# Phase hand-over, zeroing, node statistics and table summing in a GNN message-passing kernel

A Trainium2 kernel in raw Bass, reviewed for correctness before it was run.

## The reference

~~~python
import numpy as np
import jax
import jax.numpy as jnp
def _softmax(x, axis=-1):
    return jax.nn.softmax(x, axis=axis)
def _gelu(x):
    return jax.nn.gelu(x, approximate=True)
def _silu(x):
    return jax.nn.silu(x)
def _sigmoid(x):
    return jax.nn.sigmoid(x)
def _layernorm(x, axis=-1, eps=1e-05):
    m = jnp.mean(x, axis=axis, keepdims=True)
    v = jnp.var(x, axis=axis, keepdims=True)
    return (x - m) / jnp.sqrt(v + eps)
def _scatter_add(tgt, idx, src, axis=0):
    return tgt.at[idx].add(src)
def _segment_sum(src, seg, n):
    return jax.ops.segment_sum(src, seg, n)
kernel_name = 'mk_gnn_preln_d1_gnn_r8_4bba0d'
def setup_inputs(seed: int=0):
    np.random.seed(seed)
    _w = jnp.asarray
    def _rec_inputs():
        import jax
        import jax.numpy as jnp
        _gk = jax.random.key(seed)
        x = -0.000202 + 1 * jax.random.normal(jax.random.fold_in(_gk, 1), (12500, 128), jnp.float32)
        src = jax.random.randint(jax.random.fold_in(_gk, 2), (400000,), 0, 12500, jnp.int32)
        dst = jnp.minimum((12500 * jax.random.uniform(jax.random.fold_in(_gk, 3), (400000,)) ** 2.0).astype(jnp.int32), 99999)
        _o = jnp.argsort(dst, stable=True)
        src = src[_o]
        dst = dst[_o]
        edge_attr_20 = jax.random.uniform(jax.random.fold_in(_gk, 12), (400000, 20), jnp.float32, 0.0, 1)
        edge_weight = jax.random.uniform(jax.random.fold_in(_gk, 13), (400000,), jnp.float32, 0.0, 0.999998)
        return (x, src, dst, edge_attr_20, edge_weight)
    x, src, dst, edge_attr_20, edge_weight = _rec_inputs()
    def _L0_gnn_setup():
        import jax, jax.numpy as jnp
        import numpy as np
        from jax.scipy.special import erf
        N_NODES = 6250
        N_EDGES = 100000
        N_BASIS = 128
        N_RBF = 20
        N_FILT = 128
        def smu(x, alpha=0.01, mu=2.5):
            return ((1 + alpha) * x + (1 - alpha) * x * erf(mu * (1 - alpha) * x)) / 2
        key = jax.random.key(seed)
        ks = jax.random.split(key, 16)
        x = jax.random.normal(ks[0], (N_NODES, N_BASIS), dtype=jnp.float32)
        f_ij = jax.random.uniform(ks[1], (N_EDGES, N_RBF), dtype=jnp.float32)
        rcut_ij = jax.random.uniform(ks[2], (N_EDGES,), dtype=jnp.float32)
        idx_i = jnp.sort(jax.random.randint(ks[3], (N_EDGES,), 0, N_NODES))
        idx_j = jax.random.randint(ks[4], (N_EDGES,), 0, N_NODES)
        s = lambda n: 1.0 / np.sqrt(n)
        W_in2f = jax.random.normal(ks[5], (N_FILT, N_BASIS), dtype=jnp.float32) * s(N_BASIS)
        W_f1 = jax.random.normal(ks[6], (N_FILT, N_RBF), dtype=jnp.float32) * s(N_RBF)
        b_f1 = jnp.zeros((N_FILT,), jnp.float32)
        W_f2 = jax.random.normal(ks[7], (N_FILT, N_FILT), dtype=jnp.float32) * s(N_FILT)
        b_f2 = jnp.zeros((N_FILT,), jnp.float32)
        W_o1 = jax.random.normal(ks[8], (N_BASIS, N_FILT), dtype=jnp.float32) * s(N_FILT)
        b_o1 = jnp.zeros((N_BASIS,), jnp.float32)
        W_o2 = jax.random.normal(ks[9], (N_BASIS, N_BASIS), dtype=jnp.float32) * s(N_BASIS)
        b_o2 = jnp.zeros((N_BASIS,), jnp.float32)
        return dict(x=x, f_ij=f_ij, rcut_ij=rcut_ij, idx_i=idx_i, idx_j=idx_j, W_in2f=W_in2f, W_f1=W_f1, b_f1=b_f1, W_f2=W_f2, b_f2=b_f2, W_o1=W_o1, b_o1=b_o1, W_o2=W_o2, b_o2=b_o2)
    _L0_gnn_all = _L0_gnn_setup()
    _L0_gnn_in = {k: v for k, v in _L0_gnn_all.items() if k in ('W_in2f', 'W_f1', 'b_f1', 'W_f2', 'b_f2', 'W_o1', 'b_o1', 'W_o2', 'b_o2')}
    del _L0_gnn_all
    return {'x': x, 'src': src, 'dst': dst, 'edge_attr_20': edge_attr_20, 'edge_weight': edge_weight, 'L0_gnn_W_in2f': _L0_gnn_in['W_in2f'], 'L0_gnn_W_f1': _L0_gnn_in['W_f1'], 'L0_gnn_b_f1': _L0_gnn_in['b_f1'], 'L0_gnn_W_f2': _L0_gnn_in['W_f2'], 'L0_gnn_b_f2': _L0_gnn_in['b_f2'], 'L0_gnn_W_o1': _L0_gnn_in['W_o1'], 'L0_gnn_b_o1': _L0_gnn_in['b_o1'], 'L0_gnn_W_o2': _L0_gnn_in['W_o2'], 'L0_gnn_b_o2': _L0_gnn_in['b_o2']}
def reference(x, src, dst, edge_attr_20, edge_weight, L0_gnn_W_in2f, L0_gnn_W_f1, L0_gnn_b_f1, L0_gnn_W_f2, L0_gnn_b_f2, L0_gnn_W_o1, L0_gnn_b_o1, L0_gnn_W_o2, L0_gnn_b_o2):
    import jax
    import jax.numpy as jnp
    def _L0_gnn_ref(x, f_ij, rcut_ij, idx_i, idx_j, W_in2f, W_f1, b_f1, W_f2, b_f2, W_o1, b_o1, W_o2, b_o2):
        import jax, jax.numpy as jnp
        import numpy as np
        from jax.scipy.special import erf
        N_NODES = 6250
        N_EDGES = 100000
        N_BASIS = 128
        N_RBF = 20
        N_FILT = 128
        def smu(x, alpha=0.01, mu=2.5):
            return ((1 + alpha) * x + (1 - alpha) * x * erf(mu * (1 - alpha) * x)) / 2
        h = x @ W_in2f.T
        Wij = smu(f_ij @ W_f1.T + b_f1) @ W_f2.T + b_f2
        Wij = Wij * rcut_ij[:, None]
        x_ij = h[idx_j] * Wij
        agg = jax.ops.segment_sum(x_ij, idx_i, num_segments=h.shape[0])
        out = smu(agg @ W_o1.T + b_o1) @ W_o2.T + b_o2
        return out
    h = jnp.maximum(_layernorm(x, axis=-1), 0.0)
    x = x + _L0_gnn_ref(h, edge_attr_20, edge_weight, src, dst, L0_gnn_W_in2f, L0_gnn_W_f1, L0_gnn_b_f1, L0_gnn_W_f2, L0_gnn_b_f2, L0_gnn_W_o1, L0_gnn_b_o1, L0_gnn_W_o2, L0_gnn_b_o2)
    return x
_drawn_inputs = setup_inputs
def setup_inputs(seed=0):
    import zlib
    import numpy as np
    out = dict(_drawn_inputs(seed))
    spreads = {'L0_gnn_b_f1': (0.0, 0.1),
     'L0_gnn_b_f2': (0.0, 0.1),
     'L0_gnn_b_o1': (0.0, 0.1),
     'L0_gnn_b_o2': (0.0, 0.1)}
    factors = {}
    for name, (base, spread) in spreads.items():
        noise = np.random.default_rng([zlib.crc32(name.encode()), seed]).standard_normal(out[name].shape)
        drawn = base * np.exp(spread * noise) if base else spread * noise
        out[name] = jnp.asarray(drawn.astype(out[name].dtype))
    for name, factor in factors.items():
        out[name] = (out[name] * factor).astype(out[name].dtype)
    return out
~~~

## The kernel before

This version passed the check below.

Parts that the change does not touch are left out, as marked.

~~~python
import numpy as np
import concourse.bass as bass
from concourse import mybir
from contextlib import ExitStack
F32, BF16, I32, U16 = mybir.dt.float32, mybir.dt.bfloat16, mybir.dt.int32, mybir.dt.uint16
ALU = mybir.AluOpType
ACT = mybir.ActivationFunctionType
AX = mybir.AxisListType
LANES = 128
TILES_U = 4
UNIT = LANES * TILES_U
UNITS_P = 2
PAIR = UNIT * UNITS_P
TILES_P = TILES_U * UNITS_P
BODY = 4
DEEP = 4
TABLES = 6
FIRST_TABLES = 4
AHEAD_TABLES = 2
PARTS = 3
WINDOW = LANES
BANK = 512
NODE_P = 112
NODE_G = 4
GROUP = NODE_G * NODE_P
SMU_S = 2.5 * 0.99 * 2 ** 0.5
SMU_W = 0.99 / SMU_S
SMU_L = 0.01 / SMU_W
EPS = 1e-5
class Count:
    def __init__(self, base, per_iter=0, i=None):
        self.base, self.per_iter, self.i = base, per_iter, i
    def value(self, times=1, plus=0):
        fixed = self.base * times + plus
        return fixed if self.i is None else self.i * (self.per_iter * times) + fixed
    def over(self, ways):
        return Count(self.base // ways, self.per_iter // ways, self.i)
def wait_for(eng, sem, at, times=1, plus=0):
    v = at.value(times, plus)
    if at.i is None and v <= 0:
        return
    eng.wait_ge(sem, v)
def build(nc, n_nodes, n_edges, F, R, t):
    n_units = n_edges // UNIT
    n_pairs = n_units // UNITS_P
    n_tiles = n_edges // LANES
    n_iter = n_units // BODY
    rows_l = -(-n_nodes // (NODE_P * BODY * NODE_G)) * BODY * NODE_G
    n_groups = rows_l // NODE_G
    n_pad = NODE_P * rows_l
    full_lanes, last_rows = divmod(n_nodes, rows_l)
    spray = full_lanes // 16 * 16
    t_rows = rows_l + -(-LANES // NODE_P)
    dump = n_pad
    zero_n = next(n for n in range(min((2 * TILES_P - 2) * PARTS // 2, DEEP * NODE_G * PARTS // 2), 0, -1) if t_rows % n == 0)
    zero_parts = t_rows // zero_n
    late_passes = zero_parts * (TABLES - FIRST_TABLES) // 2
    pass_pairs = int(np.lcm(2, TABLES // np.gcd(TABLES, TILES_P)))
    few_pairs = next(n for n in range(2 * late_passes + 3, n_pairs, 2) if (n_pairs - 1 - n) % pass_pairs == 0)
    DVE_TABLES = TABLES * 3 // 4
    SEG_PAIRS = 4
    seg_lanes = n_pairs // SEG_PAIRS
    SEG = SEG_PAIRS * PAIR
    h3 = nc.dram_tensor("h3", [n_pad, PARTS * F], BF16, kind="Internal")
    tables = [nc.dram_tensor(f"sum_table{k}", [t_rows * NODE_P, F], F32, kind="Internal") for k in range(TABLES)]
    ends16 = nc.dram_tensor("ends16", [2, n_edges], U16, kind="Internal")
    win_dram = nc.dram_tensor("win_dram", [1, 2, n_pairs], I32, kind="Internal")
    ctx = ExitStack()
    with ctx:
        def sb(name, shape, dt=F32, stack=ctx):
            return stack.enter_context(nc.sbuf_tensor(name, shape, dt))
        def ps(name, shape, dt=F32):
            return ctx.enter_context(nc.psum_tensor(name, shape, dt))
        def sem(name):
            return ctx.enter_context(nc.semaphore(name))
# ... lines 76 to 85 left out
        w_f2 = sb("w_f2", [F, F])
        w_o1 = sb("w_o1", [F, F])
        w_o2 = sb("w_o2", [F, F])
        B_F2, B_O1, B_O2, BIASES = 0, 1, 2, 3
        bias = sb("bias", [1, PARTS, BIASES, F])
        bias_part = sb("bias_part", [1, PARTS, BIASES, F], BF16)
        bias_rows = sb("bias_rows", [LANES, BIASES, TILES_U, F], BF16)
        x_all = sb("x_all", [NODE_P, rows_l, F])
        mean_var = sb("mean_var", [NODE_P, rows_l, 2])
        stats = sb("stats", [NODE_P, 2, NODE_G, 6])
        mean_var_g = sb("mean_var_g", [NODE_P, 2, NODE_G, 2])
        rstd = sb("rstd", [NODE_P, rows_l])
        shift = sb("shift", [NODE_P, rows_l])
        hn = sb("hn", [NODE_P, 2, NODE_G, F])
        hT = sb("hT", [F, 2, NODE_G, NODE_P])
        h_rest = sb("h_rest", [NODE_P, 2, NODE_G, F])
        h_parts = sb("h_parts", [NODE_P, DEEP, NODE_G, PARTS, F], BF16)
        win_first = sb("win_first", [1, 2, n_pairs], I32)
        win_row = sb("win_row", [LANES, n_pairs])
        win_i = sb("win_i", [LANES, n_pairs], I32)
# ... lines 106 to 109 left out
        SRC, WEIGHT, DUMP = 0, 1, 2
# ... lines 111 to 115 left out
        FT = F + 1
        msg = sb("msg", [LANES, 2, TILES_U, FT])
        with ExitStack() as phase_c_only:
            tab_in = sb("tab_in", [NODE_P, DEEP, TABLES, NODE_G, F], F32, phase_c_only)
        meta = sb("meta", [LANES, 2, n_tiles])
        win = sb("win", [LANES, 2, TILES_P, PARTS * F], BF16)
# ... lines 122 to 163 left out
        s_dst = [sem(f"s_dst{q}") for q in range(2)]
        s_scat = [sem(f"s_scat{k}") for k in range(TABLES)]
        s_z, s_gelu, s_smu, s_w, s_pick, s_ph, s_hg, s_msg, s_same, s_y, s_idx, s_ysb, s_rot = (
            sem(n) for n in ("s_z", "s_gelu", "s_smu", "s_w", "s_pick", "s_ph", "s_hg", "s_msg", "s_same", "s_y",
                             "s_idx", "s_ysb", "s_rot"))
        s_metap = sem("s_metap")
        s_tie = sem("s_tie")
        s_go = sem("s_go")
        s_tab = [sem(f"s_tab{b}") for b in range(DEEP)]
        s_tab2 = [sem(f"s_tab2{b}") for b in range(DEEP)]
        s_out = sem("s_out")
        s_sum, s_aT, s_aTs, s_u, s_oe, s_os, s_om, s_of = (
            sem(n) for n in ("s_sum", "s_aT", "s_aTs", "s_u", "s_oe", "s_os", "s_om", "s_of"))
        N_LD = 7
        late_zeros = h_parts[:, :, :, :, :].rearrange("p d n s f -> p (d n s f)").bitcast(F32)[:, 0:zero_n * F].rearrange(
            "p (n f) -> p n f", f=F)
        window_slot = [0, TILES_P - 1]
        first_adds = [few_pairs * TILES_P // FIRST_TABLES if k < FIRST_TABLES else 0 for k in range(TABLES)]
        adds_to = [first_adds[k] + ((n_pairs - few_pairs) * TILES_P - k - 1) // TABLES + 1 for k in range(TABLES)]
        x_rows = t["x"][0:full_lanes * rows_l, :].rearrange("(p n) f -> p n f", n=rows_l)
        out_rows = t["out"][0:full_lanes * rows_l, :].rearrange("(p n) f -> p n f", n=rows_l)
        h3_view = h3[:, :].rearrange("(p n) f -> p n f", p=NODE_P)
        tab_view = [tb[0:n_pad, :].rearrange("(p n) f -> p n f", p=NODE_P) for tb in tables]
        lots = [(0, spray), (spray, full_lanes)]
        def loop(eng, step, n, lag):
            peeled = 1 if lag < 3 else 2
            for c in range(BODY * peeled):
                step(Step(None, c, 0, n))
            with eng.Fori(peeled, n // BODY) as i:
                for c in range(BODY):
                    step(Step(i, c, 0, n))
            for c in range(lag):
                step(Step(None, c, n, n))
        class Step:
            def __init__(self, i, c, base, n):
                self.i, self.c, self.base, self.n = i, c, base, n
            def has(self, back):
                return self.i is not None or 0 <= self.base + self.c - back < self.n
            def at(self, back=0):
                return Count(self.base + self.c - back, BODY if self.i is not None else 0, self.i)
            def pair(self, back=0):
                return Count((self.base + self.c - back) // 2, 2 if self.i is not None else 0, self.i)
            def q(self, back=0):
                return (self.c - back) // 2 % 2
            def v(self, back=0):
                return (self.c - back) % 2
            def deep(self, back=0):
                return (self.c - back) % DEEP
        block = ctx.enter_context(nc.Block())
        def either(eng, program):
            eng.wait_ge(s_flag, 1)
            anywhere = eng.value_load(general[0:1, 0:1], min_val=0, max_val=1)
            with eng.If(anywhere):
                program(True)
            with eng.Else():
                program(False)
        @block.sync
        def _(sp):
            for n_lot, (lo, hi) in enumerate(lots):
                if n_lot == 1:
                    sp.wait_ge(s_zeros, 1)
                sp.dma_start(x_all[lo:hi, :, :], x_rows[lo:hi, :, :]).then_inc(s_x, 16)
            sp.dma_start(x_all[full_lanes:full_lanes + 1, 0:last_rows, :],
                         t["x"][full_lanes * rows_l:n_nodes, :].rearrange("(p n) f -> p n f", p=1)).then_inc(s_x, 16)
            for dst, src in ((w_in[:, :], t["w_inT"]), (w_f2[:, :], t["w_f2T"]),
                             (w_o1[:, :], t["w_o1T"]), (w_o2[:, :], t["w_o2T"]),
                             (bias[0:1, 0, :, :], t["biases"])):
                sp.dma_start(dst, src).then_inc(s_ld, 16)
            sp.wait_ge(s_pool, 1)
            sp.dma_start(w_f1[0:R, :], t["w_f1T"]).then_inc(s_ld, 16)
            sp.dma_start(w_f1[R:R + 1, :], t["b_f1"]).then_inc(s_ld, 16)
# ... lines 235 to 240 left out
            sp.wait_ge(s_parts, 1)
            sp.wait_ge(s_pool, 2)
            for part in range(PARTS):
                for one in range(BIASES):
                    sp.dma_start(bias_rows[part:part + 1, one, :, :],
                                 bias_part[0:1, part, one, :].unsqueeze(1).to_broadcast([1, TILES_U, F])).then_inc(s_moved, 16)
            for e in range(2):
                sp.wait_ge(s_u16, e + 1)
                sp.dma_start(ends16[e, :].rearrange("(p e) -> p e", e=SEG), seg_u[:, e, :]).then_inc(s_e16, 16)
            def store_h(st):
                wait_for(sp, s_h2, st.at(), 1, 1)
                sp.sem_inc(s_carry, 1)
                sp.dma_start(h3_view[:, bass.ds(st.at().value() * NODE_G, NODE_G), :],
                             h_parts[:, st.deep(), :, :, :].rearrange("p n s f -> p n (s f)")).then_inc(s_hst[st.deep()], 16)
            loop(sp, store_h, n_groups, 0)
            sp.wait_ge(s_e16, 32)
            for b in range(DEEP):
                sp.wait_ge(s_hst[b], 16 * (n_groups // DEEP))
            sp.wait_ge(s_pool, 6)
            sp.wait_ge(s_zeros, 3)
            def phase_b(anywhere):
                def load_pair(p, q):
                    wait_for(sp, s_z, p, 2, -2)
                    sp.sem_inc(s_carry, 1)
                    sp.dma_start(attr[0:R, q, :], t["attrT"][:, bass.ds(p.value() * PAIR, PAIR)]).then_inc(s_attr[q], 16)
                    wait_for(sp, s_same, p, 2, -2)
                    sp.sem_inc(s_carry, 1)
                    sp.dma_start(ends[:, q, :, :],
                                 ends16[:, bass.ds(p.value() * PAIR, PAIR)].unsqueeze(0).to_broadcast([LANES, 2, PAIR])
                                 ).then_inc(s_ends[q], 16)
                    if anywhere:
                        wait_for(sp, s_win[q], p.over(2), 16 * TILES_P)
                        sp.sem_inc(s_carry, 1)
                        sp.dma_start(dst_p[:, q, :], t["dst_col"][:, bass.ds(p.value() * TILES_P, TILES_P)]).then_inc(s_dst[q], 16)
                    else:
                        first = sp.value_load(win_first[0:1, 0, bass.ds(p.value(), 1)], min_val=0, max_val=n_pad - WINDOW)
                        wait_for(sp, s_ph, p, 2, -2)
                        sp.sem_inc(s_carry, 1)
                        sp.dma_start(win[:, q, window_slot[q], :], h3[bass.ds(first, WINDOW), :]).then_inc(s_win[q], 16)
                for q in range(2):
                    load_pair(Count(q), q)
                ends_of = [1 + n * zero_parts for n in range((TABLES - FIRST_TABLES) // 2 + 1)] + [n_iter]
                for n, (lo, hi) in enumerate(zip(ends_of, ends_of[1:])):
                    with sp.Fori(lo, hi) as i:
                        for q in range(2):
                            load_pair(Count(q, 2, i), q)
                            k = FIRST_TABLES + 2 * n + q
                            if k < TABLES:
                                part = bass.ds((i - lo) * zero_n, zero_n)
                                sp.dma_start(tables[k][:, :].rearrange("(p n) f -> p n f", p=NODE_P)[:, part, :], late_zeros
                                             ).then_inc(s_zero[k], 16)
            either(sp, phase_b)
            for k in range(TABLES):
                sp.wait_ge(s_scat[k], 16 * adds_to[k])
            def node_loads(st):
                wait_for(sp, s_aT, st.at(), 1, 1 - DEEP)
                sp.sem_inc(s_carry, 1)
                for k in range(TABLES // 2):
                    sp.dma_start(tab_in[:, st.deep(), k, :, :],
                                 tab_view[k][:, bass.ds(st.at().value() * NODE_G, NODE_G), :]).then_inc(s_tab[st.deep()], 16)
            loop(sp, node_loads, n_groups, 0)
            sp.wait_ge(s_out, 16 * (len(lots) * n_groups // 2 + 1))
        @block.gpsimd
        def _(pool):
            pool.memset(w_f1[:, :], 0.0).then_inc(s_pool, 1)
            pool.memset(bias_rows[:, :, :, :], 0.0).then_inc(s_pool, 1)
            pool.memset(ones_bf[:, :], 1.0)
            pool.iota(lane[:, :], pattern=[[0, 1]], base=0, channel_multiplier=1,
                      allow_small_or_imprecise_dtypes=True)
            pool.memset(ident[:, :], 0.0)
            pool.memset(ident_bf[:, :], 0.0).then_inc(s_pool, 1)
            pool.wait_ge(s_pool, 3)
            for m in (ident, ident_bf):
                pool.affine_select(out=m[:, :], in_=m[:, :], compare_op=ALU.not_equal, fill=1.0, base=0,
                                   pattern=[[-1, LANES]], channel_multiplier=1).then_inc(s_pool, 1)
            zeros = win[0:NODE_P, :, :, :].rearrange("p q k f -> p (q k f)").bitcast(F32)[:, PARTS * F // 2:PARTS * F // 2 + zero_n * F]
            pool.wait_ge(s_zeros, 2)
            pool.wait_ge(s_x, 16 * 3)
            for k, tb in enumerate(tables[:AHEAD_TABLES]):
                pool.dma_start(tb[:, :].rearrange("(p a n) f -> p a (n f)", p=NODE_P, n=zero_n),
                               zeros.unsqueeze(1).to_broadcast([NODE_P, t_rows // zero_n, zero_n * F])).then_inc(s_zero[k], 16)
            for e in range(2):
                pool.wait_ge(s_seg[e], 16)
                pool.tensor_copy(seg_u[:, e, :], seg_i[:, e, :]).then_inc(s_u16, 1)
            pool.memset(attr[:, :, :], 1.0).then_inc(s_pool, 1)
            with pool.Fori(0, zero_parts) as part:
                pool.wait_ge(s_hn, part * (n_groups // zero_parts) + 1)
                pool.sem_inc(s_go, 1)
                for k in range(AHEAD_TABLES, FIRST_TABLES):
                    pool.dma_start(tables[k][:, :].rearrange("(p n) f -> p n f", p=NODE_P)[:, bass.ds(part * zero_n, zero_n), :],
                                   zeros.rearrange("p (n f) -> p n f", f=F)).then_inc(s_zero[k], 16)
            def phase_b(anywhere):
                def gather(p, q):
                    wait_for(pool, s_dst[q], p.over(2), 16, 16)
                    wait_for(pool, s_ph, p, 2, -2)
                    pool.sem_inc(s_go, 1)
                    for k in range(TILES_P):
                        pool.indirect_dma_start(out=win[:, q, k, :], out_offset=None, in_=h3[:, :],
                                                in_offset=bass.IndirectOffsetOnAxis(ap=dst_p[:, q, k:k + 1], axis=0),
                                                ).then_inc(s_win[q], 16)
                def scatter(p, q, adds):
                    for v in range(UNITS_P):
                        wait_for(pool, s_idx, p, 2, v + 1)
                        wait_for(pool, s_ysb, p, 2, v + 1)
                        for k in range(v * TILES_U, (v + 1) * TILES_U):
                            table, before = adds(k)
                            wait_for(pool, s_scat[table], before, 16)
                            pool.sem_inc(s_rot if k % TILES_U == TILES_U - 1 else s_go, 1)
                            pool.indirect_dma_start(out=tables[table][:, :],
                                                    out_offset=bass.IndirectOffsetOnAxis(ap=row_idx[:, q, k:k + 1], axis=0),
                                                    in_=y_sb[:, q, k, :], in_offset=None,
                                                    compute_op=ALU.add).then_inc(s_scat[table], 16)
                def first_pair(i, c, more=True):
                    p = Count(c, 2, i)
                    if anywhere and more:
                        gather(Count(c + 1, 2, i), (c + 1) % 2)
                    scatter(p, c % 2, lambda k: (k % FIRST_TABLES, Count(2 * c + k // FIRST_TABLES, 4, i)))
                def later_pairs(i, count=pass_pairs, base=few_pairs):
                    for c in range(count):
                        def adds(k):
                            tile = (base - few_pairs + c) * TILES_P + k
                            table = tile % TABLES
                            return table, Count(first_adds[table] + tile // TABLES, pass_pairs * TILES_P // TABLES, i)
                        q = (base + c) % 2
                        if anywhere and base + c + 1 < n_pairs:
                            gather(Count(base + c + 1, pass_pairs, i), 1 - q)
                        scatter(Count(base + c, pass_pairs, i), q, adds)
                for k in range(FIRST_TABLES):
                    pool.wait_ge(s_zero[k], 16 if k < AHEAD_TABLES else 16 * zero_parts)
                if anywhere:
                    for b in range(DEEP):
                        pool.wait_ge(s_hst[b], 16 * (n_groups // DEEP))
                    gather(Count(0), 0)
                    gather(Count(1), 1)
                first_pair(None, 0, more=False)
                with pool.Fori(1, few_pairs // 2 + 1) as i:
                    first_pair(i, -1)
                    first_pair(i, 0)
                for k in range(FIRST_TABLES, TABLES):
                    pool.wait_ge(s_zero[k], 16 * zero_parts)
                later_pairs(None)
                with pool.Fori(1, (n_pairs - 1 - few_pairs) // pass_pairs) as i:
                    later_pairs(i)
                later_pairs(None, 1, n_pairs - 1)
            either(pool, phase_b)
            for k in range(TABLES):
                pool.wait_ge(s_scat[k], 16 * adds_to[k])
            def node_loads(st):
                wait_for(pool, s_aT, st.at(), 1, 1 - DEEP)
                pool.sem_inc(s_go, 1)
                for k in range(TABLES // 2, TABLES):
                    pool.dma_start(tab_in[:, st.deep(), k, :, :],
                                   tab_view[k][:, bass.ds(st.at().value() * NODE_G, NODE_G), :]).then_inc(s_tab2[st.deep()], 16)
            loop(pool, node_loads, n_groups, 0)
        @block.scalar
        def _(act):
            act.dma_start(seg_i[:, 1, :], t["dst_seg"]).then_inc(s_seg[1], 16)
            act.wait_ge(s_x, 16 * 3)
            act.dma_start(seg_i[:, 0, :], t["src_seg"]).then_inc(s_seg[0], 16)
            act.dma_start(meta[:, SRC, :].bitcast(I32), t["src_col"]).then_inc(s_meta, 16)
            act.dma_start(meta[:, WEIGHT, :], t["weight_col"]).then_inc(s_meta, 16)
            act.wait_ge(s_mv, n_groups)
            act.activation(rstd[:, :], mean_var[:, :, 1], ACT.Sqrt, bias=eps[0:NODE_P, :]).then_inc(s_sqrt, 1)
            act.wait_ge(s_shift, 1)
            def normalize(g, b):
                wait_for(act, s_hT, g, 1, -1)
                for k in range(NODE_G):
                    n = bass.ds(g.value(NODE_G, k), 1)
                    last = act.activation(hn[:, b, k, :], x_all[:, n, :].rearrange("p a f -> p (a f)"),
                                          ACT.Relu, bias=shift[:, n], scale=rstd[:, n])
                last.then_inc(s_hn, 1)
            def first_part(g, b, deep):
                wait_for(act, s_hm, g, 1, 1)
                wait_for(act, s_hst[deep], g.over(DEEP), 16)
                act.copy(h_parts[:, deep, :, 0, :], p_w[b][0:NODE_P, :, :]).then_inc(s_h0, 1)
            def second_part(g, b, deep):
                wait_for(act, s_hr, g, 1, 1)
                act.copy(h_parts[:, deep, :, 1, :], h_rest[:, b, :, :]).then_inc(s_h1, 1)
            def phase_a(st):
                if st.has(0):
# ... lines 421 to 438 left out
            def rows_out(n, q, v):
                wait_for(act, s_idx, n, 1, 1)
                wait_for(act, s_rot, n, 1, -1)
                act.copy(y_sb[:, q, v * TILES_U:(v + 1) * TILES_U, :], p_y[v][:, :, 0:F]).then_inc(s_ysb, 1)
            def step(st):
                if st.has(0):
                    gelu_of(st.at(), st.v())
# ... lines 446 to 459 left out
            def node_stores(g):
# ... lines 461 to 463 left out
                for lo, hi in lots:
                    act.dma_start(out_rows[lo:hi, rows, :], x_all[lo:hi, rows, :]).then_inc(s_out, 16)
            def phase_c(st):
                if st.has(2):
# ... lines 468 to 473 left out
            act.dma_start(t["out"][full_lanes * rows_l:n_nodes, :].rearrange("(p n) f -> p n f", p=1),
                          x_all[full_lanes:full_lanes + 1, 0:last_rows, :]).then_inc(s_out, 16)
        @block.vector
        def _(dve):
            n_red = [0]
            def link(ins):
                ins.then_inc(s_red, 1)
                n_red[0] += 1
                dve.wait_ge(s_red, n_red[0])
            dve.memset(x_all[full_lanes // 32 * 32:, last_rows:, :], 0.0).then_inc(s_zeros, 1)
            dve.memset(win[:, :, :, :], 0.0).then_inc(s_zeros, 1)
            dve.memset(eps[:, :], EPS)
            dve.wait_ge(s_seg[1], 16)
            pairs_of = seg_i[:, 1, :].rearrange("p (a e) -> p a e", e=PAIR)
            dve.tensor_reduce(seg_min[:, 0, :], pairs_of, axis=AX.X, op=ALU.min)
            link(dve.tensor_reduce(seg_min[:, 1, :], pairs_of, axis=AX.X, op=ALU.max))
            link(dve.tensor_scalar(seg_min[:, 0, :], seg_min[:, 0, :], float(n_pad - WINDOW), None, ALU.min))
            link(dve.tensor_tensor(seg_min[:, 1, :], seg_min[:, 1, :], seg_min[:, 0, :], ALU.subtract))
            dve.tensor_copy(seg_win[:, :, :], seg_min[:, :, :]).then_inc(s_seg_win, 1)
            dve.wait_ge(s_x, 16 * 3)
            def node_stats(st):
                if st.has(2):
                    wait_for(dve, s_ag, st.at(2), 1, 1)
                    dve.tensor_copy(mean_var[:, bass.ds(st.at(2).value(NODE_G), NODE_G), :],
                                    mean_var_g[:, st.v(2), :, :]).then_inc(s_mv, 1)
                if st.has(0):
                    for k in range(NODE_G):
                        last = dve.bn_stats(stats[:, st.v(), k, :],
                                            x_all[:, bass.ds(st.at().value(NODE_G, k), 1), :].rearrange("p a f -> p (a f)"))
                    last.then_inc(s_st, 1)
                if st.has(1):
                    wait_for(dve, s_st, st.at(1), 1, 1)
                    wait_for(dve, s_mv, st.at(1), 1, -1)
                    dve.sem_inc(s_carry_v, 1)
                    for k in range(NODE_G):
                        last = dve.bn_aggr(mean_var_g[:, st.v(1), k, :], stats[:, st.v(1), k, :])
                    last.then_inc(s_ag, 1)
            loop(dve, node_stats, n_groups, 2)
            dve.wait_ge(s_meta, 32)
            dve.tensor_copy(meta[:, SRC, :], meta[:, SRC, :].bitcast(I32))
            dve.wait_ge(s_sqrt, 1)
            link(dve.reciprocal(rstd[:, :], rstd[:, :]))
            dve.scalar_tensor_tensor(shift[:, :], mean_var[:, :, 0], -1.0, rstd[:, :], ALU.mult, ALU.mult).then_inc(s_shift, 1)
            dve.wait_ge(s_ld, 16 * N_LD)
            for part in range(PARTS - 1):
                link(dve.tensor_copy(bias_part[0:1, part, :, :], bias[0:1, part, :, :]))
                link(dve.tensor_tensor(bias[0:1, part + 1, :, :], bias[0:1, part, :, :], bias_part[0:1, part, :, :], ALU.subtract))
            dve.tensor_copy(bias_part[0:1, PARTS - 1, :, :], bias[0:1, PARTS - 1, :, :]).then_inc(s_parts, 1)
            dve.tensor_scalar(w_f2[:, :], w_f2[:, :], SMU_W, None, ALU.mult)
            dve.tensor_scalar(w_o2[:, :], w_o2[:, :], SMU_W, None, ALU.mult)
            dve.wait_ge(s_pool, 5)
            link(dve.tensor_scalar(tie_limit[:, :].bitcast(I32), lane[:, :], -1.0, 190.0, ALU.mult, ALU.add))
            link(dve.tensor_scalar(tie_weight[:, :].bitcast(I32), tie_limit[:, :].bitcast(I32), 23, None,
                                   ALU.logical_shift_left))
            dve.tensor_scalar(tie_limit[:, :], tie_weight[:, :], 2.5, None, ALU.mult)
            dve.tensor_scalar(dump_row[:, :], lane[:, :], float(dump), None, ALU.add)
            dve.tensor_copy(msg[:, :, :, F].rearrange("p a b -> p (a b)"),
                            tie_weight[:, :].to_broadcast([LANES, 2 * TILES_U])).then_inc(s_scaled, 1)
            dve.wait_ge(s_win_ld, 32)
            dve.tensor_scalar(win_row[:, :], win_i[:, :], lane[:, :], None, ALU.add)
            link(dve.tensor_reduce(reach[:, :], win_first[:, 1, :], axis=AX.X, op=ALU.max))
            dve.tensor_scalar(general[:, :], reach[:, :], float(WINDOW) - 0.5, None, ALU.is_gt).then_inc(s_flag, 1)
            def transposed(g, b):
                wait_for(dve, s_hT, g, 1, 1)
                wait_for(dve, s_hm, g, 1, -1)
                dve.tensor_copy(hT[:, b, :, :], p_y[b][:, 0:2, :].rearrange("p a (two n) -> p (a two) n", two=2)[:, :, 0:NODE_P]).then_inc(s_hTs, 1)
            def rest_of_h(g, b, deep):
                wait_for(dve, s_h2, g, 1, -1)
                wait_for(dve, s_h0, g, 1, 1)
                dve.tensor_tensor(h_rest[:, b, :, :], p_w[b][0:NODE_P, :, :], h_parts[:, deep, :, 0, :], ALU.subtract).then_inc(s_hr, 1)
            def third_part(g, b, deep):
                wait_for(dve, s_h1, g, 1, 1)
                dve.tensor_tensor(h_parts[:, deep, :, 2, :], h_rest[:, b, :, :], h_parts[:, deep, :, 1, :], ALU.subtract).then_inc(s_h2, 1)
            def phase_a(st):
                if st.has(4):
                    rest_of_h(st.at(4), st.v(4), st.deep(4))
                if st.has(1):
                    transposed(st.at(1), st.v(1))
                if st.has(5):
                    third_part(st.at(5), st.v(5), st.deep(5))
            loop(dve, phase_a, n_groups, 5)
            for b in range(DEEP):
                dve.wait_ge(s_hst[b], 16 * (n_groups // DEEP))
            dve.memset(h_parts[:, :, :, :, :], 0.0).then_inc(s_zeros, 1)
            dve.wait_ge(s_flag, 1)
            dve.wait_ge(s_e16, 32)
            def phase_b(anywhere):
                def pair_meta(p, q):
                    wait_for(dve, s_idx, p, 2, -2)
                    tiles = bass.ds(p.value() * TILES_P, TILES_P)
                    dve.tensor_copy(meta_p[:, q, 0:2, :], meta[:, :, tiles])
                    dve.tensor_scalar(meta_p[:, q, DUMP, :], meta[:, SRC, tiles], -1.0, dump_row[:, :], ALU.mult, ALU.add
                                      ).then_inc(s_metap, 1)
# ... lines 567 to 587 left out
                def same_source(n, q, v):
                    wait_for(dve, s_y, n, 1, -1)
                    dve.tensor_tensor(same[:, v, :, :],
                                      ends[:, q, 0, v * UNIT:(v + 1) * UNIT].rearrange("p (k e) -> p k e", k=TILES_U),
                                      meta_p[:, q, SRC, v * TILES_U:(v + 1) * TILES_U].unsqueeze(2).to_broadcast([LANES, TILES_U, LANES]),
                                      ALU.is_equal).then_inc(s_same, 1)
                def step(st):
                    if st.has(0) and st.v() == 0:
                        pair_meta(st.pair(), st.q())
# ... lines 597 to 610 left out
            def sum_tables(g, deep):
                for loads, n_loads in ((s_tab, TABLES // 2), (s_tab2, TABLES - TABLES // 2)):
                    wait_for(dve, loads[deep], g.over(DEEP), 16 * n_loads, 16 * n_loads)
                for k in range(1, DVE_TABLES):
                    if k > 1:
                        wait_for(dve, s_sum, g, DVE_TABLES - 1, k - 1)
                    dve.tensor_tensor(tab_in[:, deep, 0, :, :], tab_in[:, deep, 0, :, :], tab_in[:, deep, k, :, :],
                                      ALU.add).then_inc(s_sum, 1)
# ... lines 619 to 624 left out
            def output(g, b):
                wait_for(dve, s_om, g, 1, 1)
                rows = bass.ds(g.value() * NODE_G, NODE_G)
                dve.tensor_tensor(x_all[:, rows, :], p_y[b][0:NODE_P, 0:2, :].rearrange("p a (two n) -> p (a two) n", two=2),
                                  x_all[:, rows, :], ALU.add).then_inc(s_of, 1)
            def phase_c(st):
                if st.has(0):
# ... lines 632 to 638 left out
        def _(pe):
            pe.wait_ge(s_ld, 16 * N_LD)
            pe.wait_ge(s_pool, 5)
            def transpose_nodes(g, b):
                wait_for(pe, s_hn, g, 1, 1)
                wait_for(pe, s_hTs, g, 1, -1)
                for k in range(NODE_G):
# ... lines 646 to 659 left out
            loop(pe, phase_a, n_groups, 2)
            pe.wait_ge(s_h2, n_groups)
            pe.wait_ge(s_scaled, 1)
            pe.wait_ge(s_moved, 16 * PARTS * BIASES)
            def phase_b(anywhere):
# ... lines 665 to 690 left out
                def sum_same(n, v):
# ... lines 692 to 696 left out
                    last.then_inc(s_y, 1)
                def step(st):
                    if st.has(1):
                        filter2(st.at(1), st.v(1))
# ... lines 701 to 709 left out
            def transpose_sums(g, b, deep):
                for loads, n_loads in ((s_tab, TABLES // 2), (s_tab2, TABLES - TABLES // 2)):
                    wait_for(pe, loads[deep], g.over(DEEP), 16 * n_loads, 16 * n_loads)
                wait_for(pe, s_sum, g, DVE_TABLES - 1, DVE_TABLES - 1)
                wait_for(pe, s_aTs, g, 1, -1)
                left = [0] + list(range(DVE_TABLES, TABLES))
                for k in range(NODE_G):
                    for n, j in enumerate(left):
                        last = pe.matmul(p_w[b][:, k, 0:NODE_P], tab_in[:, deep, j, k, :], ident[0:NODE_P, 0:NODE_P],
                                         start=(n == 0), stop=(n == len(left) - 1))
                last.then_inc(s_aT, 1)
            def hidden(g, b):
# ... lines 722 to 725 left out
                pe.matmul(out, w_o1[:, :], hT[:, b, :, :], start=False, stop=True).then_inc(s_u, 1)
            def last_layer(g, b):
                wait_for(pe, s_os, g, 1, 1)
                wait_for(pe, s_of, g, 1, -1)
                pe.matmul(p_y[b][0:NODE_P, 0:2, :].rearrange("p a n -> p (a n)"), ones_bf[:, 0:NODE_P],
                          bias_rows[:, B_O2, :, :].rearrange("p k f -> p (k f)"), start=True, stop=False)
                for k in range(NODE_G):
                    last = pe.matmul(p_y[b][0:NODE_P, k // 2, k % 2 * LANES:k % 2 * LANES + F],
                                     attr[:, 1, b * BANK + k * NODE_P:b * BANK + (k + 1) * NODE_P], w_o2[:, :],
                                     start=False, stop=(k == NODE_G - 1))
                last.then_inc(s_om, 1)
            def phase_c(st):
                if st.has(2):
                    hidden(st.at(2), st.v(2))
                if st.has(3):
                    last_layer(st.at(3), st.v(3))
                if st.has(1):
                    transpose_sums(st.at(1), st.v(1), st.deep(1))
            loop(pe, phase_c, n_groups, 3)
def kernel(**inputs):
    import concourse.bacc as bacc
    from concourse.bass_utils import run_bass_kernel_spmd as run
    x = np.asarray(inputs["x"])
    n_nodes, F = x.shape
    attr = np.asarray(inputs["edge_attr_20"])
    n_edges, R = attr.shape
    padded = -(-n_edges // (BODY * UNIT)) * (BODY * UNIT)
    def pad(a):
        out = np.zeros((padded,) + a.shape[1:], a.dtype)
        out[:n_edges] = a
        return out
    def col(a):
        return np.ascontiguousarray(a.reshape(-1, LANES).T)
    src, dst = pad(np.asarray(inputs["src"])), pad(np.asarray(inputs["dst"]))
    dst[n_edges:] = dst[n_edges - 1]
    g = {k[len("L0_gnn_"):]: np.asarray(v) for k, v in inputs.items() if k.startswith("L0_gnn_")}
    arrays = {
        "x": np.ascontiguousarray(x),
# ... lines 764 to 778 left out
    t = {k: nc.dram_tensor(f"in_{k}", a.shape, mybir.dt.from_np(a.dtype), kind="ExternalInput").ap()
         for k, a in arrays.items()}
    t["out"] = nc.dram_tensor("out", (n_nodes, F), F32, kind="ExternalOutput").ap()
# ... lines 782 to 785 left out
~~~

## The change

The change shortens the hand-over from the node phase to the edge phase. The sync engine starts the first edge loads before every h3 store has landed, and GpSimd, not VectorE, clears `h_parts` as the source of the late table zeroing. Node statistics run in groups of eight rows with a two-step loop body, and the zeroing of the two tables done beside phase A is spread over more points. In the last phase VectorE adds five of the six tables, and TensorE issues the last layer before the next hidden layer.

~~~diff
--- before.py
+++ after.py
@@ -22,8 +22,9 @@
 BANK = 512
 NODE_P = 112
 NODE_G = 4
 GROUP = NODE_G * NODE_P
+STATS_G = 8
 SMU_S = 2.5 * 0.99 * 2 ** 0.5
 SMU_W = 0.99 / SMU_S
 SMU_L = 0.01 / SMU_W
 EPS = 1e-5
@@ -56,9 +57,9 @@
     zero_parts = t_rows // zero_n
     late_passes = zero_parts * (TABLES - FIRST_TABLES) // 2
     pass_pairs = int(np.lcm(2, TABLES // np.gcd(TABLES, TILES_P)))
     few_pairs = next(n for n in range(2 * late_passes + 3, n_pairs, 2) if (n_pairs - 1 - n) % pass_pairs == 0)
-    DVE_TABLES = TABLES * 3 // 4
+    DVE_TABLES = TABLES - 1
     SEG_PAIRS = 4
     seg_lanes = n_pairs // SEG_PAIRS
     SEG = SEG_PAIRS * PAIR
     h3 = nc.dram_tensor("h3", [n_pad, PARTS * F], BF16, kind="Internal")
@@ -91,10 +92,10 @@
         bias_part = sb("bias_part", [1, PARTS, BIASES, F], BF16)
         bias_rows = sb("bias_rows", [LANES, BIASES, TILES_U, F], BF16)
         x_all = sb("x_all", [NODE_P, rows_l, F])
         mean_var = sb("mean_var", [NODE_P, rows_l, 2])
-        stats = sb("stats", [NODE_P, 2, NODE_G, 6])
-        mean_var_g = sb("mean_var_g", [NODE_P, 2, NODE_G, 2])
+        stats = sb("stats", [NODE_P, 2, STATS_G, 6])
+        mean_var_g = sb("mean_var_g", [NODE_P, 2, STATS_G, 2])
         rstd = sb("rstd", [NODE_P, rows_l])
         shift = sb("shift", [NODE_P, rows_l])
         hn = sb("hn", [NODE_P, 2, NODE_G, F])
         hT = sb("hT", [F, 2, NODE_G, NODE_P])
@@ -184,24 +185,24 @@
         out_rows = t["out"][0:full_lanes * rows_l, :].rearrange("(p n) f -> p n f", n=rows_l)
         h3_view = h3[:, :].rearrange("(p n) f -> p n f", p=NODE_P)
         tab_view = [tb[0:n_pad, :].rearrange("(p n) f -> p n f", p=NODE_P) for tb in tables]
         lots = [(0, spray), (spray, full_lanes)]
-        def loop(eng, step, n, lag):
-            peeled = 1 if lag < 3 else 2
-            for c in range(BODY * peeled):
-                step(Step(None, c, 0, n))
-            with eng.Fori(peeled, n // BODY) as i:
-                for c in range(BODY):
-                    step(Step(i, c, 0, n))
+        def loop(eng, step, n, lag, body=BODY):
+            peeled = 1 if lag + 1 < body else 2
+            for c in range(body * peeled):
+                step(Step(None, c, 0, n, body))
+            with eng.Fori(peeled, n // body) as i:
+                for c in range(body):
+                    step(Step(i, c, 0, n, body))
             for c in range(lag):
-                step(Step(None, c, n, n))
+                step(Step(None, c, n, n, body))
         class Step:
-            def __init__(self, i, c, base, n):
-                self.i, self.c, self.base, self.n = i, c, base, n
+            def __init__(self, i, c, base, n, body):
+                self.i, self.c, self.base, self.n, self.body = i, c, base, n, body
             def has(self, back):
                 return self.i is not None or 0 <= self.base + self.c - back < self.n
             def at(self, back=0):
-                return Count(self.base + self.c - back, BODY if self.i is not None else 0, self.i)
+                return Count(self.base + self.c - back, self.body if self.i is not None else 0, self.i)
             def pair(self, back=0):
                 return Count((self.base + self.c - back) // 2, 2 if self.i is not None else 0, self.i)
             def q(self, back=0):
                 return (self.c - back) // 2 % 2
@@ -253,12 +254,9 @@
                 sp.dma_start(h3_view[:, bass.ds(st.at().value() * NODE_G, NODE_G), :],
                              h_parts[:, st.deep(), :, :, :].rearrange("p n s f -> p n (s f)")).then_inc(s_hst[st.deep()], 16)
             loop(sp, store_h, n_groups, 0)
             sp.wait_ge(s_e16, 32)
-            for b in range(DEEP):
-                sp.wait_ge(s_hst[b], 16 * (n_groups // DEEP))
             sp.wait_ge(s_pool, 6)
-            sp.wait_ge(s_zeros, 3)
             def phase_b(anywhere):
                 def load_pair(p, q):
                     wait_for(sp, s_z, p, 2, -2)
                     sp.sem_inc(s_carry, 1)
@@ -273,13 +271,17 @@
                         sp.sem_inc(s_carry, 1)
                         sp.dma_start(dst_p[:, q, :], t["dst_col"][:, bass.ds(p.value() * TILES_P, TILES_P)]).then_inc(s_dst[q], 16)
                     else:
                         first = sp.value_load(win_first[0:1, 0, bass.ds(p.value(), 1)], min_val=0, max_val=n_pad - WINDOW)
+                        if p.i is None:
+                            for b in range(DEEP):
+                                sp.wait_ge(s_hst[b], 16 * (n_groups // DEEP))
                         wait_for(sp, s_ph, p, 2, -2)
                         sp.sem_inc(s_carry, 1)
                         sp.dma_start(win[:, q, window_slot[q], :], h3[bass.ds(first, WINDOW), :]).then_inc(s_win[q], 16)
                 for q in range(2):
                     load_pair(Count(q), q)
+                sp.wait_ge(s_pool, 7)
                 ends_of = [1 + n * zero_parts for n in range((TABLES - FIRST_TABLES) // 2 + 1)] + [n_iter]
                 for n, (lo, hi) in enumerate(zip(ends_of, ends_of[1:])):
                     with sp.Fori(lo, hi) as i:
                         for q in range(2):
@@ -322,14 +324,19 @@
             for e in range(2):
                 pool.wait_ge(s_seg[e], 16)
                 pool.tensor_copy(seg_u[:, e, :], seg_i[:, e, :]).then_inc(s_u16, 1)
             pool.memset(attr[:, :, :], 1.0).then_inc(s_pool, 1)
+            beside = range(AHEAD_TABLES, FIRST_TABLES)
             with pool.Fori(0, zero_parts) as part:
-                pool.wait_ge(s_hn, part * (n_groups // zero_parts) + 1)
-                pool.sem_inc(s_go, 1)
-                for k in range(AHEAD_TABLES, FIRST_TABLES):
+                for n, k in enumerate(beside):
+                    per_part = n_groups // zero_parts
+                    pool.wait_ge(s_hn, part * per_part + 1 + n * per_part // len(beside))
+                    pool.sem_inc(s_go, 1)
                     pool.dma_start(tables[k][:, :].rearrange("(p n) f -> p n f", p=NODE_P)[:, bass.ds(part * zero_n, zero_n), :],
                                    zeros.rearrange("p (n f) -> p n f", f=F)).then_inc(s_zero[k], 16)
+            for b in range(DEEP):
+                pool.wait_ge(s_hst[b], 16 * (n_groups // DEEP))
+            pool.memset(h_parts[:, :, :, :, :], 0.0).then_inc(s_pool, 1)
             def phase_b(anywhere):
                 def gather(p, q):
                     wait_for(pool, s_dst[q], p.over(2), 16, 16)
                     wait_for(pool, s_ph, p, 2, -2)
@@ -367,10 +374,8 @@
                         scatter(Count(base + c, pass_pairs, i), q, adds)
                 for k in range(FIRST_TABLES):
                     pool.wait_ge(s_zero[k], 16 if k < AHEAD_TABLES else 16 * zero_parts)
                 if anywhere:
-                    for b in range(DEEP):
-                        pool.wait_ge(s_hst[b], 16 * (n_groups // DEEP))
                     gather(Count(0), 0)
                     gather(Count(1), 1)
                 first_pair(None, 0, more=False)
                 with pool.Fori(1, few_pairs // 2 + 1) as i:
@@ -398,9 +403,9 @@
             act.wait_ge(s_x, 16 * 3)
             act.dma_start(seg_i[:, 0, :], t["src_seg"]).then_inc(s_seg[0], 16)
             act.dma_start(meta[:, SRC, :].bitcast(I32), t["src_col"]).then_inc(s_meta, 16)
             act.dma_start(meta[:, WEIGHT, :], t["weight_col"]).then_inc(s_meta, 16)
-            act.wait_ge(s_mv, n_groups)
+            act.wait_ge(s_mv, rows_l // STATS_G)
             act.activation(rstd[:, :], mean_var[:, :, 1], ACT.Sqrt, bias=eps[0:NODE_P, :]).then_inc(s_sqrt, 1)
             act.wait_ge(s_shift, 1)
             def normalize(g, b):
                 wait_for(act, s_hT, g, 1, -1)
@@ -493,23 +498,23 @@
             dve.wait_ge(s_x, 16 * 3)
             def node_stats(st):
                 if st.has(2):
                     wait_for(dve, s_ag, st.at(2), 1, 1)
-                    dve.tensor_copy(mean_var[:, bass.ds(st.at(2).value(NODE_G), NODE_G), :],
+                    dve.tensor_copy(mean_var[:, bass.ds(st.at(2).value(STATS_G), STATS_G), :],
                                     mean_var_g[:, st.v(2), :, :]).then_inc(s_mv, 1)
                 if st.has(0):
-                    for k in range(NODE_G):
+                    for k in range(STATS_G):
                         last = dve.bn_stats(stats[:, st.v(), k, :],
-                                            x_all[:, bass.ds(st.at().value(NODE_G, k), 1), :].rearrange("p a f -> p (a f)"))
+                                            x_all[:, bass.ds(st.at().value(STATS_G, k), 1), :].rearrange("p a f -> p (a f)"))
                     last.then_inc(s_st, 1)
                 if st.has(1):
                     wait_for(dve, s_st, st.at(1), 1, 1)
                     wait_for(dve, s_mv, st.at(1), 1, -1)
                     dve.sem_inc(s_carry_v, 1)
-                    for k in range(NODE_G):
+                    for k in range(STATS_G):
                         last = dve.bn_aggr(mean_var_g[:, st.v(1), k, :], stats[:, st.v(1), k, :])
                     last.then_inc(s_ag, 1)
-            loop(dve, node_stats, n_groups, 2)
+            loop(dve, node_stats, rows_l // STATS_G, 2, body=2)
             dve.wait_ge(s_meta, 32)
             dve.tensor_copy(meta[:, SRC, :], meta[:, SRC, :].bitcast(I32))
             dve.wait_ge(s_sqrt, 1)
             link(dve.reciprocal(rstd[:, :], rstd[:, :]))
@@ -551,11 +556,8 @@
                     transposed(st.at(1), st.v(1))
                 if st.has(5):
                     third_part(st.at(5), st.v(5), st.deep(5))
             loop(dve, phase_a, n_groups, 5)
-            for b in range(DEEP):
-                dve.wait_ge(s_hst[b], 16 * (n_groups // DEEP))
-            dve.memset(h_parts[:, :, :, :, :], 0.0).then_inc(s_zeros, 1)
             dve.wait_ge(s_flag, 1)
             dve.wait_ge(s_e16, 32)
             def phase_b(anywhere):
                 def pair_meta(p, q):
@@ -734,12 +736,12 @@
                                      attr[:, 1, b * BANK + k * NODE_P:b * BANK + (k + 1) * NODE_P], w_o2[:, :],
                                      start=False, stop=(k == NODE_G - 1))
                 last.then_inc(s_om, 1)
             def phase_c(st):
+                if st.has(3):
+                    last_layer(st.at(3), st.v(3))
                 if st.has(2):
                     hidden(st.at(2), st.v(2))
-                if st.has(3):
-                    last_layer(st.at(3), st.v(3))
                 if st.has(1):
                     transpose_sums(st.at(1), st.v(1), st.deep(1))
             loop(pe, phase_c, n_groups, 3)
 def kernel(**inputs):
~~~

## The check

The check is the build for the chip, then a run in the instruction-level simulator with its race detector on. The run must end, and the outputs must be finite and agree with the reference within bounds. The ways it can end:

A. it passes
B. a data race: two accesses to the same memory (SBUF, PSUM or DRAM) that nothing orders, a PSUM bank conflict among them
C. a semaphore race: a wait that different increments can meet, or an increment or clear that is not ordered with a wait and can change what the wait sees
D. deadlock or hang: instructions wait on each other for ever, whether the build finds the cycle, the simulator stops, or the run times out
E. NaN or inf turns up in an output or on the way
F. wrong values: finite, but they differ from the reference by more than the check allows
G. a read of memory that was never written or still holds another tile's data, or an access out of bounds
H. the build refuses the kernel: no space, an operand or instruction that the hardware rules do not allow, or a check of the builder such as low-precision accumulation
I. the chip stops the program with an error

## The review, before the run

Sizes: `rows_l`=112, `n_groups`=28, `n_pairs`=392, `t_rows`=114, `zero_n`=19, `zero_parts`=6, `few_pairs`=19, `n_iter`=196.

**h3 stores against window loads.** This is the riskiest move, because sync no longer waits for `s_hst` before phase B. In the window branch the four waits for 16*7=112 now stand between `value_load` and the `win` load, for pairs 0 and 1. Every later load follows them in sync's program order. In the gather branch sync never reads h3. GpSimd does, and it now waits on all four `s_hst` before `either`.

**`h_parts` clear.** GpSimd waits for `s_hst[b]` ≥ 112 on all four buffers before its memset. Each store waited for `s_h2`. That semaphore follows VectorE's `third_part`, which follows ScalarE's two copies, so every earlier reader and writer is ordered. Increments of `s_pool` are w_f1 1, bias_rows 2, ident_bf 3, two selects 4 and 5, attr 6, h_parts 7. `sp.wait_ge(s_pool, 7)` precedes the only loops that read `late_zeros`. That view takes 2432 of 3072 fp32 words. The third `s_zeros` increment is gone, and so is its only visible wait.

**Early edge loads.** `attr` needs `s_pool` 6 and `ends` needs `s_e16` 32; both waits remain. The window slots cover fp32 words 0–191 and 2880–3071 of `win`. The `zeros` view covers 192–2623, so zeroing DMAs still in flight do not overlap them. VectorE's memset of `win` is ordered before these loads through `s_h2`. In the gather branch `s_zero` is waited for before any slot is written.

**VectorE without its `s_hst` wait.** Its phase-B code visibly touches neither `h_parts` nor h3. Its final `s_h1` wait implies that ScalarE and TensorE work of phase A is done. `s_e16` still protects `seg_u`.

**Deadlock at the hand-over.** GpSimd waits on sync's stores, and sync waits for `s_pool` 7 only after issuing them. The spread waits on `s_hn` reach at most 5*4+1+2=23 of 28. `s_zero[2]` and `s_zero[3]` still gain 6*16=96 each.

**Statistics.** There are 14 groups and body 2, and `lag + 1 < body` is false, so two bodies are peeled. Steps 0–3 are peeled, `Fori(2, 7)` gives 4–13, and the tail finishes aggregate 13 and copies 12 and 13. Loop rows reach 16*6+8+7=111. Parity is right because every body starts even. `bn_stats` on step j follows the wait for `s_ag` ≥ j-1, so aggregate j-2 has read its slot. Aggregate j-1 waits for `s_mv` ≥ j-2, so copy j-3 is done. ScalarE waits for 14. For body 4, `lag + 1 < body` equals the old `lag < 3`. `deep()` still assumes body 4, but `node_stats` does not call it.

**Table sums.** `DVE_TABLES`=5 gives four adds per group. The waits scale by `DVE_TABLES - 1`, and TensorE adds `[0, 5]`. Both engines wait for both load semaphores. `s_aT` follows all adds, so refilling `tab_in` is safe.

**Phase C order on TensorE.** `last_layer(j-3)` now precedes `hidden(j-2)`. It needs `s_os` of j-3, whose chain starts at `hidden(j-3)` one step earlier, so there is no cycle unless omitted code puts j-2 work ahead of it. `p_y` is guarded by `s_of`. `hidden` still follows `last_layer(j-4)`, and `transpose_sums` stays last.

**Space and numerics.** `stats` and `mean_var_g` grow by 256 bytes per partition together. One more fp32 add on VectorE replaces an identity matmul, which is harmless.

The least trusted place is the hand-over: omitted allocations could share memory in a way the removed waits used to cover. The visible chains (`s_h2`, `s_e16`, `s_pool`, `s_flag` and the moved `s_hst` waits among them) cover everything seen.

Chances: A 88%, B 5%, C 1%, D 2%, E 0.5%, F 1%, G 1%, H 1%, I 0.5%.

Forecast: A.

## The result

The version passed the check.

## Which parts matter

Each of these was run through the same check:

- the change without its part at lines 257 to 277 (from `for b in range(DEEP):`) of the kernel before: deadlocked ("DeadlockException: Deadlock detected! / simulate(): machine quiescent with 33 timeline(s) still parked — deadlock: /   core 0 I-157: parked on SemWait { wait: SyncWait { sync_type: semaphore, id: 113, ant_name: Some("s_zeros"), wait_mode: sem_ge_imm, wait_value: Some(3), wait_reg: None }, receive_overhead_ns: 0 }")
- the change without its part at lines 282 to 372 (from `ends_of = [1 + n * zero_parts for n in range((TABLES - FIRST_TABLES) /`) of the kernel before: gave wrong values ("output 0 (12500, 128): relative error 3.151e-01 (under 2e-2 is asked for); farthest at (3623, 98): 5.863553047180176 for 2.07944917678833")
- the change without its part at lines 508 to 741 (from `for k in range(NODE_G):`) of the kernel before: was refused by the build ("IndexError: For AP AP { tensor: Py(0x7f63b1696c00), offset: Int(0), ap: BoxedI64Pairs([[224, 112], [2, 112], [1, 2]]), const_val: None, runtime_checks: RuntimeChecks(None), dep_tracking_offset: None }, index DynSlice(start=RuntimeValue(val=BinaryOp(left=RuntimeValue(val=BinaryOp(left=RuntimeValue(val=RegisterHandles(handles=(RegisterHandle(name="DVE_DVE_loop_fori_3497_i_snap_3500", engine=DVE),)), min_val=1, max_val=6, guaranteed_mod_val=0, out_of_modulus=1), right=RuntimeValue(val=32, min_val=32, max_val=32, guaranteed_mod_val=0, out_of_modulus=32), op=")

## Why

The run passed. The three runs with a part left out fit the counts, and show that none of those three parts can be left out alone.

**The clear of `h_parts` changes engine and semaphore.** Before, VectorE's memset gave the third `s_zeros` increment, and sync waited with `sp.wait_ge(s_zeros, 3)`. Now GpSimd's memset gives the seventh `s_pool` increment, and sync waits with `sp.wait_ge(s_pool, 7)`.

With lines 257 to 277 left out, sync keeps the old wait. In code order it stands after `loop(sp, store_h, n_groups, 0)` and before `either(sp, phase_b)`. VectorE's two visible increments, for `x_all` and `win`, stand far earlier in its own program, and the third is removed. The tool reports a park on `s_zeros` with `wait_value: Some(3)`. This is a lost increment, not a cycle: no later instruction supplies it, and sync never starts the edge loads that others need.

With lines 282 to 372 left out, neither VectorE nor GpSimd clears `h_parts`, and the new wait for 7 is absent too, so nothing stops. `late_zeros` reads the last node parts as fp32 words, and tables 4 and 5 start from them instead of zero. The result was finite with relative error 3.151e-01. In the version that passes, the memset is ordered after the stores by `pool.wait_ge(s_hst[b], 16 * (n_groups // DEEP))`, which is 112 per buffer, and before the zeroing DMAs by `s_pool` 7.

**h3 before the window loads.** Pairs 0 and 1 have `p.i is None`, so sync passes four waits for 112 before its first `win` load. Later pairs follow in sync's program order. A test that skipped pair 0 would let a load read h3 rows whose stores are still in flight; that slip was not run.

**Group size and trip count of the statistics.** With lines 508 to 741 left out, the copy already uses `STATS_G` while the call still passes `n_groups` and the default body of 4. The step is then 32 rows per trip, with the trip number from 1 to 6, on a dimension of 112. The build refused it with an `IndexError`. The full change uses 14 groups and body 2. Trips run from 2 to 6, and the highest row is 16*6+8+7=111.

**Table sums.** `DVE_TABLES` is 5, so VectorE makes four adds per group. TensorE's wait, `DVE_TABLES - 1` times the group plus the same, and its list `[0, 5]` both derive from that name. All six tables enter once. A list left at the old `[0, 4, 5]` would have added table 4 twice; not run.

**What is not settled.** No run removed `s_pool` 7, the moved `s_hst` waits, the spread `s_hn` waits or the TensorE reordering alone. The last part bundled the reordering with the statistics and stopped at the build. The gather branch is probably not exercised: a pair holds 1024 of 400000 edges sorted by `dst`, drawn as 12500 times a squared uniform. Its span is about 64 nodes at most, below the limit of 127.5 in `general`. GpSimd's moved `s_hst` wait runs in both branches, but that it guards the gathers rests on reading alone.

## On a chip

The pass says nothing of speed on a chip, which is the point of the earlier hand-over and the spread zeroing, and nothing shown measures it. The new cross-engine use of GpSimd's memset should carry over: the Trainium skill's "GPSIMD Engine Reference" says an instruction completes only when all eight cores have finished and written data has landed. Whether anything else differs on a chip is not run.

## The review in hindsight

The forecast was right. The deciding step followed the clear across engines: the list of `s_pool` increments up to 7, and "The third `s_zeros` increment is gone, and so is its only visible wait." Two left-out runs fit this: the old wait without its increment deadlocks, and without the clear and the wait for 7 the output is wrong.

The count for the statistics was also sound: 14 groups, body 2, highest row 111. The build refusal shows what the mixed state does.

One real gap is coverage. The review treats the window and gather branches alike and does not ask which one this input takes. The `dst` draw in `setup_inputs` and the threshold in `general` point to the window branch. The reasoning about `s_hst` on GpSimd before `gather` is therefore argued from code and probably not exercised by the pass.

## What to carry to other kernels

When an initialising write moves to another engine, follow at least these together: the old increment, each wait on it, the new increment with its wait, and the waits that place the write after the memory's earlier readers and writers. Leaving the old wait behind parked an engine for ever, and losing the write together with its new wait gave finite wrong outputs with no report of a race. When a group size changes, recompute the trip count and the highest index of each loop that slices by it; here the mixed state was refused by the build.
